# A change to a kernel

A Trainium2 kernel in raw Bass. Each change is traced through the code before it is run; then its result is given, and at the end why.

## The inputs

The reference program's inputs, by name, type and shape:

~~~text
x: float32 [6250, 256]
src: int32 [100000]
dst: int32 [100000]
edge_weight: float32 [100000]
L0_mix_W_qk: float32 [2, 256, 256]
L0_mix_b_qk: float32 [2, 256]
L0_mix_W_v: float32 [256, 256]
L0_mix_b_v: float32 [256]
L0_mix_gamma: float32 [256]
L0_mix_beta: float32 [256]
L0_ffn_gamma: float32 [256]
L0_ffn_beta: float32 [256]
L0_ffn_Wr: float32 [256, 8]
L0_ffn_br: float32 [8]
L0_ffn_W1: float32 [8, 256, 512]
L0_ffn_b1: float32 [8, 512]
L0_ffn_W2: float32 [8, 512, 256]
L0_ffn_b2: float32 [8, 256]
~~~

## The kernel

This version passes the check below. Parts that the changes do not touch are left out, as marked.

~~~python
from contextlib import ExitStack
import concourse.bass as bass
from concourse import mybir
F32 = mybir.dt.float32
BF16 = mybir.dt.bfloat16
I32 = mybir.dt.int32
U32 = mybir.dt.uint32
ALU = mybir.AluOpType
ACT = mybir.ActivationFunctionType
AX_X = mybir.AxisListType.X
P = 128
PI = 3.141592653589793
MAGIC = 12582912.0
# ... lines 14 to 16 left out
def gnn_layer(nc, x, src, dst, edge_weight, W_qk, b_qk, W_v, b_v, bn_gamma, bn_beta,
              gamma, beta, Wr, br, W1, b1, W2, b2, out):
    N, D = x.shape
    NE = src.shape[0]
    NX, _, H = W1.shape
    KB = D // P
    NT = (N + P - 1) // P
    FULL = N // P
    TAIL = N - FULL * P
    EPS = 1e-5
    EP = 125
    EL = NE // EP
    EVEN = EP - EP % 16
    BL = 200
    NB = NE // BL
# ... lines 32 to 37 left out
    BK = 16
    PB = EL // BK
    HB = 7
    HL = 80
    HP = HB * EL // HL
    HC = 9
    RC = 33
    NCH = HC + RC
    RB = 11
    PH = HL // BK
    CK = 3
# ... lines 49 to 53 left out
    LEVELS = 6
# ... lines 55 to 57 left out
    STRIDE = N + P + 22
    PASS = (N + P - 1) // P + NX
    MT = 2 * (PASS + PASS % 2)
    HALF = NX * STRIDE + P
    NR = NX + 1
    TOKEN, MEAN, DEV, GATE = D, D + 1, D + 2, D + 3
    DM = D + 6
    DC = D + 2 * NX + 2
    AVG = D + 2 * NX
# ... lines 67 to 73 stand in the diff
            return ctx.enter_context(nc.sbuf_tensor(name, shape, dt))
# ... lines 75 to 79 left out
        incl_out = incl_d[0:NB, :].rearrange("(p c) l -> p (c l)", p=EP)
# ... lines 81 to 84 left out
        send_d = dram("send_d", [2 * HALF, DM])
        first_d = dram("first_d", [N, D])
# ... lines 87 to 109 left out
        row_all = R1[:, :].rearrange("p (t d) -> p t d", t=NT)
# ... lines 111 to 135 left out
        chunk.at = early_rows.at
# ... lines 137 to 165 left out
        found_at.at = 3 * 4 * D
# ... lines 167 to 172 left out
        found_at.at = at_pick
        past_h, mask_h, picked_h = found_at(HC, BK + 1), found_at(HC, BK), found_at(HC, HREC, BK)
        assert found_at.at <= at_both
        found_at.at = at_pick
# ... lines 177 to 179 left out
        found_at.at = at_both
# ... lines 181 to 204 left out
        before = tabled(CK * P)
# ... lines 206 to 220 left out
        late = Carve(R4)
        xt = [late(4, D) for _ in range(2)]
# ... lines 223 to 239 stand in the diff
        trib = sb("trib", [P, P], BF16)
        ones = sb("ones", [P, P])
# ... lines 242 to 244 left out
        prow = sb("prow", [P, 1])
# ... lines 246 to 316 left out
        base18 = sb("base18", [P, 2 * NR])
# ... lines 318 to 320 left out
        ends_i = sb("ends_i", [1, 2 * NR], I32)
        topd = sb("topd", [P, NT])
        wexp = sb("wexp", [P, NT])
        w_a = sb("w_a", [P, NT])
        zrow = sb("zrow", [P, DM])
        ntile = sb("ntile", [P, 2, NR])
        upto = sb("upto", [P, 2 * NR])
        reglen = sb("reglen", [P, 2, NR])
        walk = sb("walk", [P, 2, 2 * NR])
        past = sb("past", [P, 2 * NR])
        entry = sb("entry", [P, 2])
        tiles12 = sb("tiles12", [P, 2])
        pairs12 = sb("pairs12", [P, 2])
        pmul = sb("pmul", [1, 2, 6])
        padd = sb("padd", [1, 6])
# ... lines 336 to 339 left out
        pairs_i = sb("pairs_i", [1, 6], I32)
        ttab = sb("ttab", [1, 2, MT], I32)
        twin_banks = [ctx.enter_context(nc.psum_tensor(f"banks{i}", [P, 1024], F32)) for i in range(4)]
        bank = [twin_banks[i // 2][:, 512 * (i % 2):512 * (i % 2) + 512] for i in range(8)]
# ... lines 344 to 349 left out
        S = {}
        for n in ("const consts tables edges keys_loaded bias_k wload xld0a xld0b xld1 xld2 xld3 xld4 xld5 xld_tail sines dve act pool pe ends_in "
# ... lines 352 to 363 stand in the diff
            return nc.Fori(lo, hi, engines=bass.OrderedEngineSet([eng.engine]), head_slot={eng.engine: 0})
# ... lines 365 to 375 left out
        def settle(eng):
            eng.sem_inc(S["dve_settled"] if eng is nc.vector else S["pool_settled"], 1)
# ... lines 378 to 385 left out
        RANGED, SUMMED, HEAD_SUMMED, TOTALLED, SPLIT, LOW_A, LOW_B, HIGH, HIST_READ, BLOCKS, PAIRED, PAIRS_READ, HEADED, FACTORS, PICKED, PLACED, GAM_IN, SCANNED, CARRIED, RESCALED, SCALED = range(1, 22)
# ... lines 387 to 392 stand in the diff
        def ranks_of(g):
# ... lines 394 to 403 left out
        def cells_view(span):
            g0, g1, _ = span
            half, at = cells_of(g0)
# ... lines 407 to 427 left out
        def over_tiles(v, nt):
            return v.rearrange("p (a d) -> p a d", a=1).broadcast_to([v.shape[0], nt, v.shape[1]])
        def half_of(q, h):
            return 2 * q - 1 + h if q else 0
        def group(q):
            return (4, P) if q else (1, TAIL)
        def first_tile(q):
            return 4 * (q - 1) if q else FULL
        BATCH = ((FULL, NT), (0, 4), (4, 8), (8, 16), (16, 32), (32, FULL))
        NG12 = FULL // 4
# ... lines 438 to 443 left out
        def _(sp):
# ... lines 445 to 498 left out
            sp.wait_ge(S["hrec_out"], 32)
            sp.wait_ge(S["edge_dve"], SCALED)
            for e in range(NX):
                if e:
                    sp.wait_ge(S["w_loaded"], 32 * e)
                sp.dma_start(w1s[:, e], W1[e].rearrange("(k p) h -> p k h", p=P)).then_inc(S["w_loaded"], 16)
                sp.dma_start(w2s[:, e], W2[e].rearrange("(k p) d -> p k d", p=P)).then_inc(S["w_loaded"], 16)
            sp.wait_ge(S["const"], 7)
            for c in range(2):
                r = c * HALF + NX * STRIDE
                sp.dma_start(send_d[r:r + P, :], zrow[:, :]).then_inc(S["zeros_out"], 16)
            sp.wait_ge(S["ngroups"], 1)
# ... lines 511 to 547 stand in the diff
            rest = sp.value_load(pairs_i[0:1, 3:4], min_val=LEAST, max_val=MT // 4)
            with loop(sp, 0, rest) as j:
                reload_tiles(half_less + j)
        @block.gpsimd
        def _(pool):
# ... lines 553 to 602 left out
            pool.sem_inc(S["tables"], 1)
# ... lines 604 to 634 left out
            pool.sem_inc(S["edge_pool"], 1)
# ... lines 636 to 647 left out
            pool.sem_inc(S["edge_pool"], 1)
            link(TSp(erec[:, :, 0], incl, sums4[0:EP, 0:1], 1.0, ALU.add, ALU.mult))
            link(TSp(hrec[:, :, 0], h_incl, sums4[0:HP, 1:2], 1.0, ALU.add, ALU.mult))
            pool.sem_inc(S["edge_pool"], 1)
# ... lines 652 to 654 left out
            pool.sem_inc(S["edge_pool"], 1)
            link(TTp(d_f, erec[:, :, 1], erec[:, :, 2], ALU.subtract))
            pool.sem_inc(S["edge_pool"], 1)
# ... lines 658 to 660 left out
            pool.sem_inc(S["edge_pool"], 1)
# ... lines 662 to 740 left out
            pool.sem_inc(S["edge_pool"], 1)
            pool.wait_ge(S["sines"], 9)
            link(TTp(rec[:, :, 3], d_f, sine, ALU.mult))
            pool.sem_inc(S["edge_pool"], 1)
# ... lines 745 to 775 left out
            pool.wait_ge(S["addrow_ok"], 1)
            pl = chain(pool, S["addparts_ok"])
            for i in range(3):
# ... lines 779 to 781 left out
                if i < 2:
                    pl(TTp(addrow, addrow, addhi, ALU.subtract))
# ... lines 784 to 803 stand in the diff
                settle(pool)
                nc.gpsimd.indirect_dma_start(
# ... lines 806 to 816 stand in the diff
                    send_back(2 * k + b, b, first_d)
# ... lines 818 to 823 stand in the diff
            for b in range(2):
                pool.wait_ge(S[f"ysc{b}"], half * 16)
# ... lines 826 to 841 left out
        def _(act):
# ... lines 843 to 1046 left out
                better(k, 5)
# ... lines 1048 to 1054 stand in the diff
            act.wait_ge(S["pe"], 5)
            nc.scalar.activation(comb[:, :, 0:D], bank[0].rearrange("p (a b) -> p a b", a=KB), ACT.Copy).then_inc(S["comb_moved"], 1)
            def norms(q, nt=4, r=P):
                act.wait_ge(S["std_need"], q + 1)
                at = first_tile(q)
                dev = row_all[0:r, at:at + nt, DEV]
                for t in range(at, at + nt):
                    last = nc.scalar.activation(squares[0:r, t - at, :], row_all[0:r, t, 0:D], ACT.Square, bias=row_all[0:r, t, MEAN:MEAN + 1], scale=-1.0,
                                                accum_out=row_all[0:r, t, DEV:DEV + 1])
                last.then_inc(S["squared"], 1)
                act.wait_ge(S["squared"], q + 1)
                nc.scalar.activation(dev, dev, ACT.Sqrt, bias=eps_sq[0:r, :], scale=(1.0 + EPS) / D).then_inc(S["std_done"], 1)
            def normed(q, nt=4, r=P):
                act.wait_ge(S["scl_ready"], q + 1)
                for t in range(nt):
# ... lines 1070 to 1086 stand in the diff
                    last = nc.scalar.activation(xmT[b][:, kb * P:(kb + 1) * P], bank[b][:, kb * P:(kb + 1) * P], ACT.Identity,
# ... lines 1088 to 1094 stand in the diff
                        act.wait_ge(S["h_psum"], i * 2 + (c // 2 + 1))
                    if c == H // P - 1:
# ... lines 1097 to 1101 left out
            def moe_step(i, b, left=3):
                if left > 2:
# ... lines 1104 to 1117 stand in the diff
                moe_step(m * 2 + j, j, 2 - j)
        @block.vector
        def _(dve):
# ... lines 1121 to 1124 left out
            own = chain(dve, S["dve_own"])
# ... lines 1126 to 1197 left out
                nc.vector.tensor_tensor_scan(incl, in_i, in_j, 0.0, ALU.add, ALU.add).then_inc(S["edge_dve"], 1)
# ... lines 1199 to 1213 left out
                nc.vector.tensor_tensor_scan(h_incl, ones[0:HP, 0:1].broadcast_to([HP, HL]), h_last, 0.0, ALU.mult, ALU.add).then_inc(S["edge_dve"], 1)
            def take_counts():
                dve.wait_ge(S["pe"], 1)
                nc.vector.tensor_copy(sums4[:, :], misc[:, 0:4]).then_inc(S["edge_dve"], 1)
# ... lines 1218 to 1228 left out
                TT(hist_lo[h], by_block(ends_lo, h * half_c, (h + 1) * half_c, P), over_tiles(col0[0:EP, 0:P], half_c), ALU.is_equal).then_inc(S["edge_dve"], 1)
# ... lines 1230 to 1233 left out
                TT(head_hi, by_block(ends_hi, PB, PB + PH, HC, HP), over_tiles(col0[0:HP, 0:HC], PH), ALU.is_equal).then_inc(S["edge_dve"], 1)
            def take_hist():
                dve.wait_ge(S["edge_pe"], HIST)
                nc.vector.tensor_copy(counted[:, :], misc[:, P:P + NCH]).then_inc(S["edge_dve"], 1)
# ... lines 1238 to 1269 left out
                nc.vector.tensor_tensor_scan(hrec[:, :, 4], h_prod, h_b, 0.0, ALU.mult, ALU.add).then_inc(S["edge_dve"], 1)
            def take_pairs():
                dve.wait_ge(S["edge_pe"], PAIR_SUMS)
                nc.vector.tensor_copy(sums3[:, :], misc[:, 4:7]).then_inc(S["edge_dve"], 1)
# ... lines 1274 to 1294 left out
                    dve.sem_inc(S["edge_dve"], 1)
# ... lines 1296 to 1323 left out
                dve.sem_inc(S["edge_dve"], 1)
# ... lines 1325 to 1341 left out
                nc.vector.tensor_tensor_scan(pair_T, ones[0:NCH, 0:1].broadcast_to([NCH, P]), misc[0:NCH, P:2 * P], 0.0, ALU.mult, ALU.add).then_inc(S["edge_dve"], 1)
# ... lines 1343 to 1351 left out
                dve.sem_inc(S["edge_dve"], 1)
# ... lines 1353 to 1450 left out
                nc.vector.tensor_copy(last16, lastw).then_inc(S["swapped"], 1)
# ... lines 1452 to 1513 left out
                nc.vector.tensor_reduce(bad[:, 5:6], over.rearrange("p b g -> p (b g)"), AX_X, ALU.add).then_inc(S["pair_dve"], 1)
# ... lines 1515 to 1541 left out
                dve.sem_inc(S["pair_dve"], 1)
# ... lines 1543 to 1554 left out
                dve.sem_inc(S["pair_dve"], 1)
# ... lines 1556 to 1638 left out
            link = own
# ... lines 1640 to 1658 stand in the diff
            dve.wait_ge(S["pe"], 3)
# ... lines 1660 to 1665 left out
            for kb in range(KB):
# ... lines 1667 to 1673 stand in the diff
            link(TT(small[:, 8:10], small[:, 8:10], bng_c[:, :], ALU.mult))
            for kb in range(KB):
                last = TS(lam[:, kb, :], lam[:, kb, :], mvl[:, kb, 0:1], small[:, 8 + kb:9 + kb], ALU.subtract, ALU.mult)
            link(last)
# ... lines 1678 to 1691 stand in the diff
            pl(TS(addrow[:, AVG:AVG + 1], addrow[:, AVG:AVG + 1], 1.0 / D, None, ALU.mult))
            dve.wait_ge(S["pe"], 6)
            nc.vector.tensor_copy(addrow[:, D:D + NX], bank[7][:, 0:NX]).then_inc(S["addrow_ok"], 1)
# ... lines 1695 to 1710 left out
            nc.vector.tensor_reduce(csum[:, :], comb[:, :, 0:D], AX_X, ALU.add).then_inc(S["comb_dve"], 1)
# ... lines 1712 to 1714 left out
            nc.vector.tensor_copy(comb[:, :, D:D + NX], bank[6][:, 0:KB * NX].rearrange("p (a e) -> p a e", a=KB)).then_inc(S["comb_dve"], 1)
# ... lines 1716 to 1739 left out
            def norm_scales(q, nt=4, r=P):
                dve.wait_ge(S["std_done"], q + 1)
                if q > 1:
                    dve.wait_ge(S["z_ready"], q - 1)
                xl(nc.vector.reciprocal(scl[0:r, q % 2, 0:nt], row_all[0:r, first_tile(q):first_tile(q) + nt, DEV]))
                STT(shift[0:r, q % 2, 0:nt], row_all[0:r, first_tile(q):first_tile(q) + nt, MEAN], -1.0, scl[0:r, q % 2, 0:nt], ALU.mult, ALU.mult)\
                    .then_inc(S["scl_ready"], 1)
            def choose(q, nt=4, r=P):
# ... lines 1748 to 1761 left out
                dve.sem_inc(S["msk_ready"], 1)
            def place_rows(q, nt=4, r=P):
                dve.wait_ge(S["rank_psum"], q + 1)
                xl(TT(slot18[0:r, 0:nt, :], bank[6][0:r, 0:nt * 2 * NR].rearrange("p (t e) -> p t e", t=nt),
                      over_tiles(base18[0:r, :], nt), ALU.add))
                TT(base18[:, :], bank[6][:, 4 * 2 * NR:5 * 2 * NR], base18[:, :], ALU.add)
                xl(TT(sel[0:r, 0:nt, :], ohb[0:r, 0:nt, :], slot18[0:r, 0:nt, :], ALU.mult))
# ... lines 1769 to 1817 stand in the diff
            def numbers_back(i, b, k):
                dve.wait_ge(S["dest_ready"], i + 1)
                at_least(dve, S[f"ysc{b}"], k * 16)
                nc.vector.tensor_copy(dest_now[b][:, :], get_now[b][:, :]).then_inc(S["back_own"], 1)
                dve.wait_ge(S["back_own"], i + 1)
            def row_again(i, b, uses):
                dve.wait_ge(S[f"xm{b}"], uses * 16 + 16)
                TS(rebuilt[b], xm[b][:, 0:D], xm[b][:, DEV:DEV + 1], xm[b][:, MEAN:MEAN + 1], ALU.mult, ALU.add)
                nc.vector.tensor_copy(gates[b][:, :], xm[b][:, GATE:GATE + 2]).then_inc(S["u_done"], 1)
# ... lines 1827 to 1831 left out
            def results(i, b, uses):
                dve.wait_ge(S["y_psum"], i + 2)
                TT(yb[b], bank[6 + b][:, 0:D], b2t[b], ALU.add).then_inc(S["y_done"], 1)
# ... lines 1835 to 1841 left out
            def with_bias(i, b, j):
                dve.wait_ge(S["hT_done"], i + 2)
                STT(blend[b], b2t[b], wsecond[b][:, :], blend[b], ALU.mult, ALU.add).then_inc(S["t_done"], 1)
            def blended(i, b, j):
                dve.wait_ge(S["t_done"], j * 2 + (b + 1))
                dve.wait_ge(S["y_psum"], i + 2)
                STT(yb[b], bank[6 + b][:, 0:D], wsecond[b][:, :], blend[b], ALU.mult, ALU.add).then_inc(S["y_done"], 1)
            def ahead(i, b, k):
                const = isinstance(i, int)
                destinations(i + 2, b, (i + 2) // 2 if const else k + 1)
# ... lines 1852 to 1870 stand in the diff
                    after(k * 2 + b, b, k)
                    results(k * 2 + b, b, k)
# ... lines 1873 to 1889 left out
        def _(pe):
# ... lines 1891 to 2108 left out
            with loop(pe, 0, n) as k:
# ... lines 2110 to 2132 left out
                turn_L(k + 1)
# ... lines 2134 to 2140 stand in the diff
                        last = tr(bank[bk][:, b * D + a * P:b * D + (a + 1) * P], src_[:, a, b * P:(b + 1) * P], ident[:, :])
            last.then_inc(S["pe"], 1)
            apply_v(n, 0)
            def values(db):
                for kb in range(KB):
# ... lines 2146 to 2157 stand in the diff
                mm(bank[3][:, NX:2 * NX], bet_c[:, kb:kb + 1].broadcast_to([P, P]), wr_s[:, kb, :], start=(kb == 0), stop=(kb == KB - 1))
# ... lines 2159 to 2165 stand in the diff
                       start=(kb == 0), stop=(kb == KB - 1))
# ... lines 2167 to 2171 left out
            for ib in range(KB):
                for kb in range(KB):
# ... lines 2174 to 2180 stand in the diff
            last.then_inc(S["pe"], 1)
# ... lines 2182 to 2191 left out
            last.then_inc(S["comb_pe"], 1)
# ... lines 2193 to 2200 left out
            def sum_pe(q, h):
                nt, r = group(q)
                j = half_of(q, h)
                if j > 2:
                    pe.wait_ge(S["x2_done"], j - 2)
                for t in range(2 * h, min(2 * h + 2, nt)):
                    into = sums[j % 3][0:r, t % 2, :]
                    mm(into, onesb[0:96, 0:r], addparts[:, :], start=True, stop=False)
                    for kb in range(KB):
                        at = (first_tile(q) + t) * P
                        last = mm(into, xnT[:, kb, at:at + r], comb[:, kb, :], start=False, stop=(kb == KB - 1))
                last.then_inc(S["x2_psum"], 1)
            def rank_pe(q):
                pe.wait_ge(S["msk_ready"], q + 1)
                mm(bank[6][:, 0:5 * 2 * NR], trib[:, :], ohb[:, :, :].rearrange("p t e -> p (t e)"), start=True, stop=False)
                for t in range(4):
# ... lines 2217 to 2239 stand in the diff
                for kb in range(KB):
                    last = tr(bank[b][:, kb * P:(kb + 1) * P], xm[b][:, kb * P:(kb + 1) * P], ident[:, :])
                last.then_inc(S["xmT_psum"], 1)
            def first_product(i, b):
                pe.wait_ge(S["xmT_done"], i + 1)
                pe.wait_ge(S["w1_own"], i + 1)
                at_least(pe, S["hT_done"], i)
                for c in range(H // P):
                    for kb in range(KB):
                        last = mm(bank[2 + 2 * b + c // 2][:, (c % 2) * P:(c % 2 + 1) * P], w1c[b][:, kb, c * P:(c + 1) * P],
                                  xmT[b][:, kb * P:(kb + 1) * P], start=(kb == 0), stop=(kb == KB - 1))
                    if c % 2:
                        last.then_inc(S["h_psum"], 1)
            def second_product(i, b):
                e = expert_of(i)
                pe.wait_ge(S["hT_done"], i + 2)
                pe.wait_ge(S["y_done"], i + 1)
                for c in range(H // P):
                    last = mm(bank[6 + b][:, 0:D], hT[b][:, c, :],
                              w2s[:, bass.ds(e, 1), c, :].rearrange("p a h -> p (a h)"),
                              start=(c == 0), stop=(c == H // P - 1))
                last.then_inc(S["y_psum"], 1)
            def moe_step(i, b, k, left=3):
                const = isinstance(i, int)
                if left > 2:
                    turn_x(i + 2, b, (i + 2) // 2 if const else k + 1)
                if left > 1 and (not const or i + 1 >= 0):
# ... lines 2267 to 2277 stand in the diff
                moe_step(m * 2 + j, j, m, 2 - j)
# ... lines 2279 to 2296 left out
~~~

## The check

Each version is built for the chip and then run in the instruction-level simulator with its race detector on. The run must end, and the outputs must be finite and agree with the reference within bounds. A version can fail by a data race, a semaphore race, a deadlock, NaN or inf, wrong values, a read of memory that it has not written, or a refusal by the build. The simulator fills memory that was never written with NaN and refuses most reads of bytes that still belong to an earlier tile.

## Change 1, to the kernel above

~~~diff
--- before.py
+++ after.py
@@ -67,7 +67,10 @@
     NXF = 4
     LEAST = ((N + P - 1) // P + 1) // 2
     EARLY = 17
-    assert NCH % CK == 0 and HC % CK == 0 and HP * HL == HB * EL and HL % BK == 0 and RC == 3 * RB and EP * EL == NE and EL % BL == 0 and TAIL and D == 2 * P and H % P == 0 and MT <= P and 4 <= EARLY < LEAST and 3 * (EARLY - 1) >= NT - 1
+    KA = 8
+    CP = 7
+    SOON = 1 + 4 * CP
+    assert NCH % CK == 0 and HC % CK == 0 and HP * HL == HB * EL and HL % BK == 0 and RC == 3 * RB and EP * EL == NE and EL % BL == 0 and TAIL and D == 2 * P and H % P == 0 and MT <= P and KA // 2 <= EARLY < LEAST and KA % 2 == 0 and (SOON - 1) * P - NX * (P - 1) >= KA * P and CP + 3 < FULL // 4 and 3 * (EARLY - 1) >= NT - 1
     ctx = ExitStack()
     with ctx:
         def sb(name, shape, dt=F32):
@@ -223,17 +226,23 @@
         squares = late(4, D)
         PT, lam = [squares[:, 2 * i:2 * i + 2, :] for i in range(2)]
         Lleft = squares[:, 3, :].rearrange("p (g n) -> p g n", g=G)
+        b2B = late(NX, D)
+        soon, soon_left, took_next = [late(NX) for _ in range(3)]
+        took, soon_entry = late(NX + 1), late(2)
+        soon_walk = late(2, NX + 1)
         moe = Carve(R2)
-        b2B = moe(NX, D)
         w1c = [moe(KB, H) for _ in range(2)]
-        xm = [moe(DM) for _ in range(2)]
         xmT = [moe(D) for _ in range(2)]
         hT = [moe(H // P, P) for _ in range(2)]
+        assert moe.at <= 4 * CP * P
+        moe.at = NT * P
+        xm = [moe(DM) for _ in range(2)]
         yb = [moe(D) for _ in range(2)]
+        b2t = [moe(D) for _ in range(2)]
         rebuilt = [moe(D) for _ in range(2)]
         firsts = [moe(D) for _ in range(2)]
-        b2t = [moe(D) for _ in range(2)]
         blend = [moe(D) for _ in range(2)]
+        assert moe.at <= NT * P + 4 * CP * P
         ident = sb("ident", [P, P])
         identb = sb("identb", [P, P], BF16)
         tri = sb("tri", [P, P])
@@ -352,12 +361,12 @@
                   "xn_ready xT_psum xT_done keys_psum ebias_ready exp_done exT_psum exT_done "
                   "mix_psum mix_acc LT_psum o1_psum W_done o2_psum Y_done Jt_own Lleft_own V_psum V_done M_psum M_done "
                   "blk_seen rows_in pos_seen recs_in found_own flds_own flds_ready taken Ot_ready scaled_rows TB_psum marks_ready Lready B_ready GT_psum GT_done Rt_ready ST_ready Y_ready D_psum D_done "
-                  "incl_out ends_out rec_out rstd_ready ngroups combT_ok comb_pe comb_dve setup_own wrg_ok x2_psum x2_done "
+                  "incl_out ends_out rec_out rstd_ready ngroups combT_ok comb_pe comb_dve merge_dve x2_psum x2_done "
                   "std_need squared std_done scl_ready z_ready msk_ready rank_psum slot_ready "
-                  "w_loaded bias_loaded ends_ready pads0 pads1 zeros_out entry_ready entry_psum tiles_ready top_sent next_sent gates_ok xt0 xt1 xm0 xm1 dest_ready back_own "
+                  "w_loaded bias_loaded early_sent soon_entry_ready soon_psum soon_ready ends_ready pads0 pads1 zeros_out entry_ready entry_psum tiles_ready top_sent next_sent gates_ok xt0 xt1 xm0 xm1 dest_ready back_own "
                   "xmT_psum xmT_done w1_own b1_loaded h_psum hT_done y_psum y_done ysc0 ysc1 "
                   "first0 first1 mixed u_done t_done wexp_need wexp_done "
-                  "ev0 ev1 ev2 ev3 abs_own onehot_ok onehot_dve row_psum rank_own placed_ok T_psum Bsum_own xstats_ok pn_ok pT_ok lamstats_ok bn_ok hits_own M_ready comb_moved addrow_ok addparts_ok parts_made dve_settled pool_settled idx_set dve_own edge_dve edge_pool edge_pe pair_dve edges_h erec_out hrec_out empty_group swap_ready swapped").split():
+                  "ev0 ev1 ev2 ev3 abs_own onehot_ok onehot_dve row_psum rank_own placed_ok T_psum Bsum_own xstats_ok hits_own M_ready comb_moved addrow_ok addparts_ok parts_made dve_settled pool_settled idx_set dve_own edge_dve edge_pool edge_pe pair_dve edges_h erec_out hrec_out empty_group swap_ready swapped").split():
             S[n] = sem("s_" + n)
         block = ctx.enter_context(nc.Block())
         def loop(eng, lo, hi):
@@ -387,6 +396,7 @@
         HEAD_IN, ENDS, HEADS, ANGLES, DIFFERED, CLAMPED, NUMBERS_OUT, PAIR_RECORDS = range(1, 9)
         HIST, BASES, PAIR_SUMS, TURNED, ROW, BACK, TURNED_BACK, OVERS, U_A, U_B, SWAPPED = range(1, 12)
         ROWS_OF, FULL_ROWS, HISTORY, SCALES, FLUSHED = range(1, 6)
+        WEIGHED, SUMMED_UP, TURNED_SUMS, LAM_STATS, NORMED, SET_UP = range(1, 7)
         PERF = 6
         LATE_COL = 3584
         half_c = PB // 2
@@ -511,37 +521,44 @@
             sp.wait_ge(S["pair_dve"], FLUSHED)
             sp.dma_start(xt[0][0:TAIL, 0, :], x[FULL * P:N, :]).then_inc(S["xt0"], 16)
             for q in range(1, NG12 + 1):
+                if q == 3:
+                    sp.wait_ge(S["parts_made"], 1)
+                    sp.dma_start(b2B, b2.rearrange("e h -> (e h)").rearrange("(o n) -> o n", o=1).broadcast_to([P, NX * D]).rearrange("p (e h) -> p e h", e=NX)).then_inc(S["bias_loaded"], 16)
                 if q > 1:
                     sp.wait_ge(S["x2_done"], half_of(q - 2, 1) + 1)
                 sp.dma_start(xt[q % 2], x[(q - 1) * GRP:q * GRP, :].rearrange("(t p) d -> p t d", p=P)).then_inc(S[f"xt{q % 2}"], 16)
-            sp.wait_ge(S["x2_psum"], 2 * NG12 + 1)
-            sp.dma_start(b2B, b2.rearrange("e h -> (e h)").rearrange("(o n) -> o n", o=1).broadcast_to([P, NX * D]).rearrange("p (e h) -> p e h", e=NX)).then_inc(S["bias_loaded"], 16)
-            def pad_region(at):
-                r = sp.value_load(ends_i[0:1, at], min_val=0, max_val=2 * HALF - P)
-                sp.dma_start(send_d[bass.ds(r, P), :], zrow[:, :]).then_inc(S["pads0"], 16)
-            sp.wait_ge(S["ends_ready"], 1)
-            for e in range(NX // 2):
-                pad_region(slice(e, e + 1))
-            sp.wait_ge(S["tiles_ready"], 1)
-            sp.wait_ge(S["zeros_out"], 16 * 2)
-            sp.wait_ge(S["pads0"], 16 * (NX // 2))
-            sp.wait_ge(S["pads1"], 16 * (NX // 2))
-            sp.wait_ge(S["top_sent"], 16 * NT)
             def load_tile(i, b):
-                r = sp.value_load(ttab[0:1, 1, bass.ds(i, 1)], min_val=0, max_val=2 * HALF - P)
+                r = sp.value_load(ttab[0:1, 1, i:i + 1] if isinstance(i, int) else ttab[0:1, 1, bass.ds(i, 1)], min_val=0, max_val=2 * HALF - P)
                 sp.dma_start(xm[b], send_d[bass.ds(r, P), :]).then_inc(S[f"xm{b}"], 16)
             def reload_tiles(done):
                 for b in range(2):
                     sp.wait_ge(S["xmT_psum"], done * 2 + (b + 1))
                     sp.wait_ge(S["u_done"], done * 2 + (b + 1))
                     load_tile(done * 2 + (b + 2), b)
+            def pad_region(at):
+                r = sp.value_load(ends_i[0:1, at], min_val=0, max_val=2 * HALF - P)
+                sp.dma_start(send_d[bass.ds(r, P), :], zrow[:, :]).then_inc(S["pads0"], 16)
+            sp.wait_ge(S["soon_ready"], 1)
+            sp.wait_ge(S["early_sent"], 16 * SOON)
             for b in range(2):
                 load_tile(b, b)
+            reload_tiles(0)
+            sp.wait_ge(S["ends_ready"], 1)
+            for e in range(NX // 2):
+                pad_region(slice(e, e + 1))
+            for done in range(1, KA // 2 - 1):
+                reload_tiles(done)
+            sp.wait_ge(S["tiles_ready"], 1)
+            sp.wait_ge(S["zeros_out"], 16 * 2)
+            sp.wait_ge(S["pads0"], 16 * (NX // 2))
+            sp.wait_ge(S["pads1"], 16 * (NX // 2))
+            sp.wait_ge(S["top_sent"], 16 * (NT - SOON))
             half_less = sp.value_load(pairs_i[0:1, 5:6], min_val=LEAST - 1, max_val=MT // 4 - 1)
-            with loop(sp, 0, NX) as k:
+            first_k = KA // 2 - 1
+            with loop(sp, first_k, first_k + NX) as k:
                 reload_tiles(k)
-                pad_region(bass.ds(k + NR, 1))
-            with loop(sp, NX, half_less) as k:
+                pad_region(bass.ds(k + (NR - first_k), 1))
+            with loop(sp, first_k + NX, half_less) as k:
                 reload_tiles(k)
             sp.wait_ge(S["pads0"], 16 * (NX // 2 + NX))
             sp.wait_ge(S["next_sent"], 16 * NT)
@@ -784,20 +801,23 @@
             pool.sem_inc(S["parts_made"], 1)
             def send_row(t, c):
                 r = P if t < FULL else TAIL
+                sent = "next_sent" if c else "early_sent" if t == FULL or t < SOON - 1 else "top_sent"
                 nc.gpsimd.indirect_dma_start(
                     out=send_d, out_offset=bass.IndirectOffsetOnAxis(ap=slot_all[0:r, t, c:c + 1], axis=0),
-                    in_=row_all[0:r, t, :], in_offset=None).then_inc(S["next_sent" if c else "top_sent"], 16)
-            for q in range(NG12 + 1):
-                pool.wait_ge(S["z_ready"], q + 1)
-                pool.wait_ge(S["slot_ready"], q + 1)
-                for t in range(first_tile(q), min(first_tile(q) + 4, NT)):
-                    send_row(t, 0)
+                    in_=row_all[0:r, t, :], in_offset=None).then_inc(S[sent], 16)
             def send_back(i, b, into):
                 pool.wait_ge(S["y_done"], i + 3)
                 settle(pool)
                 nc.gpsimd.indirect_dma_start(
                     out=into, out_offset=bass.IndirectOffsetOnAxis(ap=dest_now[b][:, :], axis=0),
                     in_=yb[b], in_offset=None, bounds_check=N - 1, oob_is_err=False).then_inc(S[f"ysc{b}"], 16)
+            for q in range(NG12 + 1):
+                if q == NG12:
+                    send_back(0, 0, first_d)
+                pool.wait_ge(S["z_ready"], q + 1)
+                pool.wait_ge(S["slot_ready"], q + 1)
+                for t in range(first_tile(q), min(first_tile(q) + 4, NT)):
+                    send_row(t, 0)
             def fetch_first(i, b, n):
                 pool.wait_ge(S["dest_ready"], i + 1)
                 at_least(pool, S["mixed"], n)
@@ -806,11 +826,7 @@
                     out=firsts[b], out_offset=None, in_=first_d,
                     in_offset=bass.IndirectOffsetOnAxis(ap=get_now[b][:, :], axis=0),
                     bounds_check=N - 1, oob_is_err=False).then_inc(S[f"first{b}"], 16)
-            pool.wait_ge(S["tiles_ready"], 1)
-            half = pool.value_load(pairs_i[0:1, 0:1], min_val=LEAST, max_val=MT // 4)
-            rest = pool.value_load(pairs_i[0:1, 4:5], min_val=LEAST - 1, max_val=MT // 4 - 1)
-            for i in range(2):
-                send_back(i, i, first_d)
+            send_back(1, 1, first_d)
             pool.wait_ge(S["gates_ok"], 1)
             for k in range(1, EARLY):
                 for b in range(2):
@@ -818,6 +834,9 @@
                     for t in range(3 * (k - 1) + 2 * b, min(3 * (k - 1) + 2 + b, NT - 1)):
                         send_row(t, 1)
             send_row(NT - 1, 1)
+            pool.wait_ge(S["tiles_ready"], 1)
+            half = pool.value_load(pairs_i[0:1, 0:1], min_val=LEAST, max_val=MT // 4)
+            rest = pool.value_load(pairs_i[0:1, 4:5], min_val=LEAST - 1, max_val=MT // 4 - 1)
             with loop(pool, EARLY, half) as k:
                 for b in range(2):
                     send_back(k * 2 + b, b, first_d)
@@ -1048,7 +1067,7 @@
             moved_GT(n)
             apply_v(n, 0)
             apply_v(n, 1)
-            act.wait_ge(S["lamstats_ok"], 1)
+            act.wait_ge(S["merge_dve"], LAM_STATS)
             nc.scalar.activation(small[:, 4:6], small[:, 6:8], ACT.Sqrt, bias=eps).then_inc(S["act"], 1)
             apply_v(n, 2)
             apply_v(n, 3)
@@ -1070,17 +1089,6 @@
                     z = row_all[0:r, first_tile(q) + t, 0:D]
                     last = nc.scalar.activation(z, z, ACT.Identity, bias=shift[0:r, q % 2, t:t + 1], scale=scl[0:r, q % 2, t:t + 1])
                 last.then_inc(S["z_ready"], 1)
-            norms(0, *group(0))
-            for q in range(NG12 + 1):
-                if q < NG12:
-                    norms(q + 1, *group(q + 1))
-                normed(q, *group(q))
-            act.wait_ge(S["ends_ready"], 1)
-            for e in range(NX // 2, NX):
-                r = act.value_load(ends_i[0:1, e:e + 1], min_val=0, max_val=2 * HALF - P)
-                act.dma_start(send_d[bass.ds(r, P), :], zrow[:, :]).then_inc(S["pads1"], 16)
-            act.wait_ge(S["wexp_need"], 1)
-            nc.scalar.activation(wexp[:, :], topd[:, :], ACT.Exp).then_inc(S["wexp_done"], 1)
             def moe_in(i, b):
                 act.wait_ge(S["xmT_psum"], i + 1)
                 for kb in range(KB):
@@ -1088,7 +1096,7 @@
                                                 bias=bet_c[:, kb:kb + 1], scale=gam_c[:, kb:kb + 1])
                 last.then_inc(S["xmT_done"], 1)
             def moe_gelu(i, b):
-                e = act.value_load(ttab[0:1, 0, bass.ds(i, 1)], min_val=0, max_val=NX - 1)
+                e = act.value_load(ttab[0:1, 0, i:i + 1] if isinstance(i, int) else ttab[0:1, 0, bass.ds(i, 1)], min_val=0, max_val=NX - 1)
                 at_least(act, S["y_psum"], i)
                 for c in range(H // P):
                     if c % 2 == 0:
@@ -1104,14 +1112,29 @@
                     moe_in(i + 2, b)
                 if left > 1 and (not isinstance(i, int) or i + 1 >= 0):
                     moe_gelu(i + 1, 1 - b)
-            act.wait_ge(S["tiles_ready"], 1)
+            norms(0, *group(0))
+            for q in range(NG12 + 1):
+                if q < NG12:
+                    norms(q + 1, *group(q + 1))
+                if q == NG12:
+                    act.wait_ge(S["soon_ready"], 1)
+                    moe_step(-2, 0)
+                normed(q, *group(q))
+            act.wait_ge(S["wexp_need"], 1)
+            nc.scalar.activation(wexp[:, :], topd[:, :], ACT.Exp).then_inc(S["wexp_done"], 1)
             act.wait_ge(S["b1_loaded"], 16)
             act.wait_ge(S["bias_loaded"], 16)
             act.sem_inc(S["hT_done"], 1)
-            for i in range(-2, 0):
+            moe_step(-1, 1)
+            act.wait_ge(S["ends_ready"], 1)
+            for e in range(NX // 2, NX):
+                r = act.value_load(ends_i[0:1, e:e + 1], min_val=0, max_val=2 * HALF - P)
+                act.dma_start(send_d[bass.ds(r, P), :], zrow[:, :]).then_inc(S["pads1"], 16)
+            for i in range(KA - 4):
                 moe_step(i, i % 2)
+            act.wait_ge(S["tiles_ready"], 1)
             m = act.value_load(pairs_i[0:1, 2:3], min_val=2 * LEAST - 1, max_val=MT // 2 - 1)
-            with loop(act, 0, m) as k:
+            with loop(act, KA // 2 - 2, m) as k:
                 for b in range(2):
                     moe_step(k * 2 + b, b)
             for j in range(2):
@@ -1640,19 +1663,19 @@
             dve.wait_ge(S["wload"], 16 * 10)
             for kb in range(KB):
                 last = TS(wrg[:, kb, :], wr_s[:, kb, :], gam_c[:, kb:kb + 1], None, ALU.mult)
-            last.then_inc(S["wrg_ok"], 1)
+            last.then_inc(S["merge_dve"], 1)
             link(nc.vector.reciprocal(rsum[:, :], ssum[:, :]))
             dve.wait_ge(S["mix_acc"], NG12 + 1)
             for kb in range(KB):
                 last = TS(Pacc[:, kb, :], Pacc[:, kb, :], rsum[:, kb:kb + 1], None, ALU.mult)
             link(last)
-            dve.sem_inc(S["pn_ok"], 1)
+            dve.sem_inc(S["merge_dve"], 1)
             pl = own
             pl(nc.vector.memset(comb[:, :, AVG:DC], 0.0))
             pl(nc.vector.memset(addparts[:, :], 0.0))
             dve.wait_ge(S["pe"], 2)
             link(nc.vector.tensor_copy(PT, bank[0].rearrange("p (a b) -> p a b", a=KB)))
-            dve.sem_inc(S["pT_ok"], 1)
+            dve.sem_inc(S["merge_dve"], 1)
             apply_m(n, 0)
             link(nc.vector.tensor_copy(wqT, bank[1].rearrange("p (a b) -> p a b", a=KB)))
             pl(nc.vector.memset(addrow[:, D + NX:DC], 0.0))
@@ -1667,7 +1690,7 @@
                 last = nc.vector.bn_aggr(mvl[:, kb, :], lamstats[:, kb, :])
             link(last)
             link(nc.vector.tensor_copy(small[:, 6:8], mvl[:, :, 1]))
-            dve.sem_inc(S["lamstats_ok"], 1)
+            dve.sem_inc(S["merge_dve"], 1)
             apply_m(n, 1)
             dve.wait_ge(S["act"], 7)
             link(nc.vector.reciprocal(small[:, 8:10], small[:, 4:6]))
@@ -1678,14 +1701,14 @@
             for kb in range(KB):
                 last = TS(bn[:, kb, :], lam[:, kb, :], bnb_c[:, kb:kb + 1], None, ALU.add)
             link(last)
-            dve.sem_inc(S["bn_ok"], 1)
+            dve.sem_inc(S["merge_dve"], 1)
             apply_m(n, 2)
             dve.wait_ge(S["pe"], 4)
             pl(nc.vector.tensor_copy(add_c[:, :], bank[3][:, 2 * NX:2 * NX + KB]))
             for kb in range(KB):
                 last = STT(comb[:, kb, D + NX:AVG], bank[3][:, 0:NX], -1.0 / D, wrg[:, kb, :], ALU.mult, ALU.add)
             pl(last)
-            dve.sem_inc(S["setup_own"], 1)
+            dve.sem_inc(S["merge_dve"], 1)
             pl(TT(brB[:, :], bank[3][:, NX:2 * NX], brB[:, :], ALU.add))
             pl(nc.vector.tensor_copy(addrow[:, 0:D], bank[2][:, 0:D]))
             pl(nc.vector.tensor_reduce(addrow[:, AVG:AVG + 1], addrow[:, 0:D], AX_X, ALU.add))
@@ -1769,49 +1792,17 @@
                 xl(nc.vector.tensor_reduce(slotf[0:r, 0:nt, :].rearrange("p t c -> p (t c)"),
                                            sel[0:r, 0:nt, :].rearrange("p t (c e) -> p (t c) e", c=2), AX_X, ALU.add))
                 nc.vector.tensor_copy(slot_all[0:r, first_tile(q):first_tile(q) + nt, :], slotf[0:r, 0:nt, :]).then_inc(S["slot_ready"], 1)
-            sum_rows(0, *group(0))
-            for q in range(NG12 + 1):
-                if q < NG12:
-                    sum_rows(q + 1, *group(q + 1))
-                norm_scales(q, *group(q))
-                if q > 0:
-                    place_rows(q - 1, *group(q - 1))
-                choose(q, *group(q))
-            dve.sem_inc(S["wexp_need"], 1)
-            place_rows(NG12, *group(NG12))
-            tl = own
-            regs = 2 * NR - 1
-            tl(TT(upto[:, :], base18[:, :], start18[:, :], ALU.subtract))
-            nc.vector.tensor_copy(ends_i[:, :], base18[0:1, :]).then_inc(S["ends_ready"], 1)
-            tl(TS(upto[:, :], upto[:, :], 1.0 / P, MAGIC, ALU.mult, ALU.add))
-            tl(TS(ntile[:, :, 0:NX], upto[:, :].rearrange("p (c e) -> p c e", c=2)[:, :, 0:NX], -MAGIC, None, ALU.add))
-            tl(nc.vector.tensor_reduce(tiles12[:, :], ntile[:, :, :], AX_X, ALU.add))
-            tl(TS(pairs12[:, :], tiles12[:, :], 0.5, MAGIC, ALU.mult, ALU.add))
-            tl(TS(pairs12[:, :], pairs12[:, :], -MAGIC, None, ALU.add))
-            tl(STT(ntile[:, :, NX], pairs12[:, :], 2.0, tiles12[:, :], ALU.mult, ALU.subtract))
-            flat = ntile[:, :, :].rearrange("p c e -> p (c e)")
-            STT(walk[:, 1, 0:regs], flat[:, 0:regs], -float(P), reglen[:, :, :].rearrange("p c e -> p (c e)")[:, 0:regs], ALU.mult, ALU.add)
-            tl(nc.vector.tensor_tensor_scan(upto[:, :], ones[:, 0:2 * NR], flat, 0.0, ALU.mult, ALU.add))
-            tl(TS(past[:, :], upto[:, :], prow[:, :], None, ALU.is_le))
-            tl(TT(walk[:, :, 0:regs], walk[:, :, 0:regs], over_tiles(past[:, 0:regs], 2), ALU.mult))
-            nc.vector.tensor_reduce(entry[:, :], walk[:, :, :], AX_X, ALU.add).then_inc(S["entry_ready"], 1)
-            tl(STT(padd[:, :], pmul[:, 0, :], pairs12[0:1, 0:1], padd[:, :], ALU.mult, ALU.add))
-            STT(pairs_i[:, :], pmul[:, 1, :], pairs12[0:1, 1:2], padd[:, :], ALU.mult, ALU.add)
-            dve.wait_ge(S["entry_psum"], 1)
-            tl(nc.vector.tensor_copy(ttab[:, :, :], bank[4][0:1, 0:2 * P].rearrange("p (c n) -> p c n", c=2)[:, :, 0:MT]))
-            dve.sem_inc(S["tiles_ready"], 1)
             def make_gates():
                 dve.wait_ge(S["wexp_done"], 1)
-                dve.wait_ge(S["top_sent"], 16 * NT)
+                dve.wait_ge(S["early_sent"], 16 * SOON)
+                dve.wait_ge(S["top_sent"], 16 * (NT - SOON))
                 w_a, w_b = row_all[:, :, GATE], row_all[:, :, GATE + 1]
                 tl(TS(topd[:, :], wexp[:, :], 1.0, None, ALU.add))
                 tl(nc.vector.reciprocal(w_a, topd[:, :]))
                 tl(TT(w_b, w_a, wexp[:, :], ALU.mult))
                 dve.sem_inc(S["gates_ok"], 1)
-            dve.wait_ge(S["bias_loaded"], 16)
-            dve.wait_ge(S["w_loaded"], 16 * 2 * NX)
             def expert_of(i):
-                return dve.value_load(ttab[0:1, 0, bass.ds(i, 1)], min_val=0, max_val=NX - 1)
+                return dve.value_load(ttab[0:1, 0, i:i + 1] if isinstance(i, int) else ttab[0:1, 0, bass.ds(i, 1)], min_val=0, max_val=NX - 1)
             def destinations(i, b, uses):
                 dve.wait_ge(S[f"xm{b}"], uses * 16 + 16)
                 nc.vector.tensor_copy(get_now[b][:, :], xm[b][:, TOKEN:TOKEN + 1]).then_inc(S["dest_ready"], 1)
@@ -1852,19 +1843,88 @@
                 expert_columns(i + 2, b)
             def after(i, b, k):
                 row_again(i + 2, b, (i + 2) // 2 if isinstance(i, int) else k + 1)
-            dve.sem_inc(S["y_done"], 2)
+            tl = own
+            regs = 2 * NR - 1
+            regions = slice(0, NX)
+            def soon_tables():
+                tl(TT(soon, base18[:, regions], start18[:, regions], ALU.subtract))
+                tl(TS(soon, soon, 1.0 - P, 1.0 / P, ALU.add, ALU.mult))
+                tl(TS(soon, soon, MAGIC, None, ALU.add))
+                tl(TS(soon_left, soon, -MAGIC, None, ALU.add))
+                tl(nc.vector.tensor_tensor_scan(soon, ones[:, regions], soon_left, 0.0, ALU.mult, ALU.add))
+                tl(TS(soon, soon, float(KA), None, ALU.min))
+                TS(soon_left, soon, -1.0, float(KA), ALU.mult, ALU.add)
+                TS(soon_walk[:, 0, regions], soon, prow[:, :], None, ALU.is_le)
+                nc.vector.tensor_copy(took[:, 0:1], soon[:, 0:1])
+                nc.vector.memset(took[:, NX:NX + 1], 0.0)
+                nc.vector.memset(soon_walk[:, 0, NX:NX + 1], 0.0)
+                TS(soon_walk[:, 1, NX:NX + 1], prow[:, :], float(P), None, ALU.mult)
+                tl(TT(took[:, 1:NX], soon[:, 1:NX], soon[:, 0:NX - 1], ALU.subtract))
+                TS(took_next, took[:, 1:NX + 1], float(P), None, ALU.mult)
+                tl(TS(soon_walk[:, 1, regions], took[:, regions], -float(P), float(STRIDE), ALU.mult, ALU.add))
+                tl(TT(soon_walk[:, 1, regions], soon_walk[:, 1, regions], soon_walk[:, 0, regions], ALU.mult))
+                nc.vector.tensor_reduce(soon_entry, soon_walk, AX_X, ALU.add).then_inc(S["soon_entry_ready"], 1)
+                tl(STT(walk[:, 1, regs:regs + 1], took[:, 0:1], float(P), walk[:, 1, regs:regs + 1], ALU.mult, ALU.add))
+                tl(TS(walk[:, 1, regs:regs + 1], walk[:, 1, regs:regs + 1], -float(KA * P), None, ALU.add))
+            def tables():
+                tl(TT(upto[:, :], base18[:, :], start18[:, :], ALU.subtract))
+                nc.vector.tensor_copy(ends_i[:, :], base18[0:1, :]).then_inc(S["ends_ready"], 1)
+                tl(TS(upto[:, :], upto[:, :], 1.0 / P, MAGIC, ALU.mult, ALU.add))
+                tl(TS(ntile[:, :, 0:NX], upto[:, :].rearrange("p (c e) -> p c e", c=2)[:, :, 0:NX], -MAGIC, None, ALU.add))
+                tl(nc.vector.tensor_reduce(tiles12[:, :], ntile[:, :, :], AX_X, ALU.add))
+                tl(TS(pairs12[:, :], tiles12[:, :], 0.5, MAGIC, ALU.mult, ALU.add))
+                tl(TS(pairs12[:, :], pairs12[:, :], -MAGIC, None, ALU.add))
+                tl(STT(ntile[:, :, NX], pairs12[:, :], 2.0, tiles12[:, :], ALU.mult, ALU.subtract))
+                flat = ntile[:, :, :].rearrange("p c e -> p (c e)")
+                STT(walk[:, 1, 0:regs], flat[:, 0:regs], -float(P), reglen[:, :, :].rearrange("p c e -> p (c e)")[:, 0:regs], ALU.mult, ALU.add)
+                tl(nc.vector.tensor_tensor_scan(upto[:, :], ones[:, 0:2 * NR], flat, 0.0, ALU.mult, ALU.add))
+                TT(walk[:, 1, regions], walk[:, 1, regions], took_next, ALU.add)
+                tl(TT(upto[:, regions], upto[:, regions], soon_left, ALU.add))
+                tl(TS(past[:, :], upto[:, :], prow[:, :], None, ALU.is_le))
+                tl(TT(walk[:, :, 0:regs], walk[:, :, 0:regs], over_tiles(past[:, 0:regs], 2), ALU.mult))
+                nc.vector.tensor_reduce(entry[:, :], walk[:, :, :], AX_X, ALU.add).then_inc(S["entry_ready"], 1)
+                tl(STT(padd[:, :], pmul[:, 0, :], pairs12[0:1, 0:1], padd[:, :], ALU.mult, ALU.add))
+                tl(STT(pairs_i[:, :], pmul[:, 1, :], pairs12[0:1, 1:2], padd[:, :], ALU.mult, ALU.add))
+            def work_on(i):
+                numbers_back(i, i % 2, i // 2)
+                ahead(i, i % 2, 0)
+                after(i, i % 2, 0)
+                results(i, i % 2, 0)
+            sum_rows(0, *group(0))
+            for q in range(NG12 + 1):
+                if q < NG12:
+                    sum_rows(q + 1, *group(q + 1))
+                norm_scales(q, *group(q))
+                if q > 0:
+                    place_rows(q - 1, *group(q - 1))
+                if q == CP + 1:
+                    soon_tables()
+                if q == CP + 2:
+                    dve.wait_ge(S["soon_psum"], 1)
+                    tl(nc.vector.tensor_copy(ttab[:, :, 0:KA], bank[7][0:1, 0:2 * P].rearrange("p (c n) -> p c n", c=2)[:, :, 0:KA]))
+                    dve.sem_inc(S["soon_ready"], 1)
+                choose(q, *group(q))
+                if q == NG12 - 1:
+                    dve.sem_inc(S["y_done"], 2)
+                    dve.wait_ge(S["w_loaded"], 16 * 2 * NX)
+                    ahead(-2, 0, 0)
+            dve.sem_inc(S["wexp_need"], 1)
+            ahead(-1, 1, 0)
+            place_rows(NG12, *group(NG12))
+            tables()
+            after(-2, 0, 0)
+            after(-1, 1, 0)
+            dve.wait_ge(S["bias_loaded"], 16)
+            work_on(0)
+            dve.wait_ge(S["entry_psum"], 1)
+            tl(nc.vector.tensor_copy(ttab[:, :, KA:MT], bank[0][0:1, 2 * P:4 * P].rearrange("p (c n) -> p c n", c=2)[:, :, KA:MT]))
+            dve.sem_inc(S["tiles_ready"], 1)
             half = dve.value_load(pairs_i[0:1, 0:1], min_val=LEAST, max_val=MT // 4)
             rest = dve.value_load(pairs_i[0:1, 4:5], min_val=LEAST - 1, max_val=MT // 4 - 1)
-            for i in range(-2, 2):
-                if i >= 0:
-                    numbers_back(i, i % 2, 0)
-                ahead(i, i % 2, 0)
-                after(i, i % 2, 0)
-                if i >= 0:
-                    results(i, i % 2, 0)
-                if i == -1:
-                    make_gates()
-            with loop(dve, 1, half) as k:
+            for i in range(1, KA - 4):
+                work_on(i)
+            make_gates()
+            with loop(dve, KA // 2 - 2, half) as k:
                 for b in range(2):
                     numbers_back(k * 2 + b, b, k)
                     ahead(k * 2 + b, b, k)
@@ -2134,7 +2194,7 @@
                 better(k, 5)
             transform(n)
             pe.wait_ge(S["wload"], 16 * 10)
-            pe.wait_ge(S["pn_ok"], 1)
+            pe.wait_ge(S["merge_dve"], SUMMED_UP)
             for src_, bk in ((Pacc, 0), (wq, 1)):
                 for a in range(KB):
                     for b in range(KB):
@@ -2146,12 +2206,12 @@
                     last = mm(bank[2][:, db * D:(db + 1) * D], PT[:, kb, db * P:(db + 1) * P], wv[:, kb, :],
                               start=(kb == 0), stop=(kb == KB - 1))
                 return last
-            pe.wait_ge(S["pT_ok"], 1)
+            pe.wait_ge(S["merge_dve"], TURNED_SUMS)
             values(0)
             apply_m(n, 0)
             values(1).then_inc(S["pe"], 1)
             apply_v(n, 1)
-            pe.wait_ge(S["wrg_ok"], 1)
+            pe.wait_ge(S["merge_dve"], WEIGHED)
             for kb in range(KB):
                 mm(bank[3][:, 0:NX], ones[:, :], wrg[:, kb, :], start=(kb == 0), stop=(kb == KB - 1))
             for kb in range(KB):
@@ -2159,7 +2219,7 @@
             apply_m(n, 1)
             apply_v(n, 2)
             apply_m(n, 2)
-            pe.wait_ge(S["bn_ok"], 1)
+            pe.wait_ge(S["merge_dve"], NORMED)
             for rb in range(KB):
                 for kb in range(KB):
                     mm(bank[3][:, 2 * NX + rb:2 * NX + rb + 1], bn[:, kb, rb * P:(rb + 1) * P], bq_c[:, kb:kb + 1],
@@ -2174,7 +2234,7 @@
                     last = mm(bank[0][:, ib * D:(ib + 1) * D], wqT[:, kb, ib * P:(ib + 1) * P], bn[:, kb, :],
                               start=(kb == 0), stop=(kb == KB - 1))
             last.then_inc(S["pe"], 1)
-            pe.wait_ge(S["setup_own"], 1)
+            pe.wait_ge(S["merge_dve"], SET_UP)
             for a in range(KB):
                 last = mm(bank[7][:, 0:NX], add_c[:, a:a + 1].broadcast_to([P, P]), comb[:, a, D + NX:AVG],
                           start=(a == 0), stop=(a == KB - 1))
@@ -2217,23 +2277,8 @@
                     last = mm(bank[6][:, (t + 1) * 2 * NR:5 * 2 * NR].rearrange("p (t e) -> p t e", e=2 * NR), onesb[:, :],
                               ohb[:, t:t + 1, :].broadcast_to([P, 4 - t, 2 * NR]), start=False, stop=(t == 3))
                 last.then_inc(S["rank_psum"], 1)
-            sum_pe(0, 0)
-            sum_pe(1, 0)
-            sum_pe(1, 1)
-            for q in range(NG12 + 1):
-                if q + 2 <= NG12:
-                    sum_pe(q + 2, 0)
-                if q + 2 <= NG12:
-                    sum_pe(q + 2, 1)
-                rank_pe(q)
-            pe.wait_ge(S["entry_ready"], 1)
-            for c in range(2):
-                last = tr(bank[4][0:1, c * P:(c + 1) * P], entry[:, c:c + 1], ident[:, :])
-            last.then_inc(S["entry_psum"], 1)
-            pe.wait_ge(S["tiles_ready"], 1)
-            pe.wait_ge(S["w_loaded"], 16 * 2 * NX)
             def expert_of(i):
-                return pe.value_load(ttab[0:1, 0, bass.ds(i, 1)], min_val=0, max_val=NX - 1)
+                return pe.value_load(ttab[0:1, 0, i:i + 1] if isinstance(i, int) else ttab[0:1, 0, bass.ds(i, 1)], min_val=0, max_val=NX - 1)
             def turn_x(i, b, uses):
                 pe.wait_ge(S[f"xm{b}"], uses * 16 + 16)
                 at_least(pe, S["xmT_done"], i - 1)
@@ -2267,11 +2312,38 @@
                     first_product(i + 1, 1 - b)
                 if not const or i >= 0:
                     second_product(i, b)
+            def turn_entries(of, into):
+                for c in range(2):
+                    last = tr(into[0:1, c * P:(c + 1) * P], of[:, c:c + 1], ident[:, :])
+                return last
+            sum_pe(0, 0)
+            sum_pe(1, 0)
+            sum_pe(1, 1)
+            for q in range(NG12 + 1):
+                if q + 2 <= NG12:
+                    sum_pe(q + 2, 0)
+                if q + 2 <= NG12:
+                    sum_pe(q + 2, 1)
+                if q == NG12:
+                    pe.wait_ge(S["x2_done"], half_of(NG12, 1) + 1)
+                    moe_step(-2, 0, 0)
+                rank_pe(q)
+                if q == CP + 1:
+                    pe.wait_ge(S["soon_entry_ready"], 1)
+                    turn_entries(soon_entry, bank[7]).then_inc(S["soon_psum"], 1)
+            pe.wait_ge(S["w_loaded"], 16 * 2 * NX)
+            pe.sem_inc(S["y_psum"], 1)
+            moe_step(-1, 1, 0)
+            pe.wait_ge(S["slot_ready"], NG12 + 1)
+            pe.wait_ge(S["soon_ready"], 1)
+            moe_step(0, 0, 0)
+            pe.wait_ge(S["entry_ready"], 1)
+            turn_entries(entry, bank[0][:, 2 * P:4 * P]).then_inc(S["entry_psum"], 1)
+            for i in range(1, KA - 4):
+                moe_step(i, i % 2, 0)
+            pe.wait_ge(S["tiles_ready"], 1)
             m = pe.value_load(pairs_i[0:1, 2:3], min_val=2 * LEAST - 1, max_val=MT // 2 - 1)
-            pe.sem_inc(S["y_psum"], 1)
-            for i in range(-2, 0):
-                moe_step(i, i % 2, 0)
-            with loop(pe, 0, m) as k:
+            with loop(pe, KA // 2 - 2, m) as k:
                 for b in range(2):
                     moe_step(k * 2 + b, b, k)
             for j in range(2):
~~~

### Trace

1. Hunks in order.
 - Constants KA=8, CP=7, SOON=29, with a wider assert.
 - Carving: b2B and the `soon*` tables go to R4. w1c/xmT/hT sit at R2 offset 0; xm/yb/b2t/rebuilt/firsts/blend sit at R2 offset NT*P.
 - Semaphores: setup semaphores merge into `merge_dve`; new are `early_sent`, `soon_entry_ready`, `soon_psum`, `soon_ready`.
 - SP: early b2B load, tiles 0..7 loaded early, pads moved.
 - Pool: `early_sent` split, send_back(0) and send_back(1) moved up.
 - ACT: moe_step(-2) inside the norm loop, steps 0..3 unrolled, loop from 2.
 - DVE: soon_tables, tables, work_on, ttab in two parts, gates later.
 - PE: soon entries to bank[7], final entries to `bank[0][:, 2 * P:4 * P]`, steps unrolled.

2. `merge_dve`: increments in DVE order are wrg 1, Pacc 2, PT 3, lamstats 4, bn 5, comb 6. The names are WEIGHED..SET_UP = 1..6. The completion-attached first increment is followed by linked instructions before the second. Each wait matches its producer.

3. Carve sizes: D=256, and banks 2..5 hold c//2 for two b, which suggests H=512. Then w1c 2048 + xmT 512 + hT 1024 = 3584 = 4*CP*P, an exact fit. The upper part is xm 524 + five pairs of 512 = 3084, under 3584. The R4 total and R4's earlier tenants are in left-out lines.

4. Does R2 still hold xnT? The offsets suit columns 0..3583 of kb=0 and kb=1, which belong to groups 1..7. `soon_psum` follows rank_pe(8), itself after sum_pe(10). TensorE matmuls complete in program order, so all reads of groups 1..7 are over. SP and ACT wait `soon_ready`, and DVE itself waited `soon_psum`. The overlay is ordered.

5. Early rows: tiles 0..27 and the tail make 29 sends on `early_sent`; the rest is NT-29 on `top_sent`. Both waits are for the full totals. soon_tables runs at q=8 after place_rows(7), so base18 covers exactly these rows. The assert gives 28*128 - NX*127 >= 1024, so eight full tiles exist. The rounding needs start18 to carry about -63.5, which also makes the old ceiling in tables() right; its line is left out.

6. Table arithmetic. With T the clipped running sum and C the sum of ntile, region e's late tiles begin at position KA + C[e-1] - T[e-1]; `upto += soon_left` gives that. The row sum is p*P + took[0]*P - KA*P + sum over j<e of (STRIDE - n_j*P + took[j+1]*P) = e*STRIDE + (took[e] + p - begin)*P. This is correct, and for the pad region T=KA cancels. In the soon table, row = e*STRIDE + (p - T[e-1])*P. Unlinked writes are each followed by a chained one before their reader.

7. Trip counts. SP loads 0,1, then reload_tiles(0..2) gives 2..7, and the loop from 3 loads 8 on. `k + (NR - first_k)` at k=3 gives NR, as before. PE and DVE run steps to 3, ACT runs 0..3, and all loops start at k=2, i=4. These agree.

8. Deadlock? DVE at q=NG12-1 waits xm0 >= 16. SP needs `soon_ready` and `early_sent`, both from q<=9. PE at q=NG12 waits x2_done 2*NG12+1, supplied by sum_rows(NG12) at DVE's q=NG12-1. Its moe_step(-2) gives xmT_psum 1, for which ACT waits, and rank_pe(NG12) follows. Pool's send_back(0) wants y_done 3, from results(0), which needs tile 2: SP loads it at u_done 1, after tables(). work_on(3) needs ysc1 >= 16, from send_back(1), which precedes Pool's wait for gates_ok. No cycle appears.

9. Does any early step read b2B before `bias_loaded`? ahead(-2) and ahead(-1) now precede that wait. The body of expert_columns is left out. But results(i) reads b2t[b] after ahead(i), so a copy there for tile i+2 would already spoil tile i. This does not support a fault.

10. bank[7] for the soon entries: its last reader was the addrow copy, before soon_entry_ready in DVE order. The next PE write, second_product(1,1), follows PE's `soon_ready` wait. bank[6]: PE waits slot_ready NG12+1 before second_product(0,0). Both are closed.

11. bank[0] for the final entries: who else is in it? PE moe_step(0,0,0) runs turn_x(2,0), writing `bank[0][:, 0:256]` and raising xmT_psum to 3. Then come first_product(1,1), which needs xmT_done 2, and second_product(0,0), which needs hT_done 2. Next is `turn_entries(entry, bank[0][:, 2 * P:4 * P])`, preceded only by the entry_ready wait. On ACT, hT_done 2 comes from moe_gelu(0) in moe_step(-1,1). Only afterwards do the pads and moe_step(0,0) run; its moe_in(2,0) waits xmT_psum 3 and reads `bank[0][:, 0:256]` in partitions 0..127. The wait that would order them is xmT_done 3. PE has asked only for 2, and entry_ready came from DVE's tables() with no link to moe_in(2). So a PE write into bank 0 (output partition 0, first quadrant) and an ACT read of the same bank and quadrant are unordered.

12. Do disjoint columns save it? The Trainium skill's PSUM page says two engines on the same bank and 32-partition quadrant collide even at different addresses, and that the guard must go by bank × quadrant. Columns 256..511 are the same 2 KiB bank as 0..255, so it is not closed.

13. The reader side of the same bank. DVE copies ttab from `bank[0][0:1, 2 * P:4 * P]` after entry_psum and after results(0). PE goes on to moe_step(1) and then turn_x(4,0), which writes bank 0 after xm0 >= 48 and xmT_done 3. SP loads tile 4 on u_done 3, which row_again(2) raises before that copy. Steps 1 and 2 up to turn_x(4) need y_done 2 and w1_own 3 at most, all before the copy. PE does not wait tiles_ready until step 3 has ended. A second unordered pair on bank 0 results, and DVE's copy can also meet moe_in(2)'s read. The old code used bank[4], with all of PE's MoE work behind tiles_ready.

14. Weighing: table arithmetic, counts, overlays and progress close on the printed lines. The open fault is bank 0, shared by PE, ACT and DVE without a semaphore between. It is met first at the final entry transposes, against ACT's moe_in(2). Bytes are disjoint, so values would come out right if the detector looked only at bytes; that is the remaining doubt. The forecast is a data race as a PSUM bank conflict.

Verdict before the run: it fails with a data race (chance of passing: 40 in 100).

### Result

The version failed with a data race.

~~~text
PsumBankConflict: PSUM bank conflict (core 0): PE WRITE(banks0) and the earlier Activation READ(banks0) both use PSUM bank 0, partitions 0-31, and nothing orders them: the earlier instruction is Activation instruction #402 and engine PE is only synchronized with Activation instructions through #396.
Prior Instruction I-2644 : ACT Activation out=[dt.float32@R2_set+2176:[[12544, 128], [1, 128]]] in=[dt.float32@banks0_set+128:[[1024, 128], [1, 128]], dt.float32@bet_c_set+1:[[2, 128], [1, 1]], dt.float32@gam_c_set+1:[[2, 128], [1, 1]], 0] func=ActivationFunctionType.Identity  update:S[s_xmT_done]++1
Current Instruction I-6918 :  PE Matmult wait:S[s_entry_ready]>=1 out=[dt.float32@banks0_set+256:[[1024, 1], [1, 128]]] in=[dt.float32@ident_set:[[128, 128], [1, 128]], dt.float32@entry_set:[[2, 128], [1, 1]]] start_tensor_calc=True stop_tensor_calc=True is_transpose=True tile_size=(128, 32) tile_position=(0, 0) 
~~~

## Trying a fix

Step 11 found it: I-6918 is the first final-entry transpose (`banks0_set+256`), and I-2644, Activation #402, is `moe_in(2, 0)`'s `kb=1` read (`banks0_set+128`). PE knows Activation only through #396. Step 13's pair, DVE's copy against `turn_x(4, 0)`, is mended too.

~~~diff
--- before.py
+++ after.py
@@ -2339,8 +2339,10 @@
             moe_step(0, 0, 0)
             pe.wait_ge(S["entry_ready"], 1)
+            pe.wait_ge(S["xmT_done"], 3)
             turn_entries(entry, bank[0][:, 2 * P:4 * P]).then_inc(S["entry_psum"], 1)
             for i in range(1, KA - 4):
+                if i == 2:
+                    pe.wait_ge(S["tiles_ready"], 1)
                 moe_step(i, i % 2, 0)
-            pe.wait_ge(S["tiles_ready"], 1)
             m = pe.value_load(pairs_i[0:1, 2:3], min_val=2 * LEAST - 1, max_val=MT // 2 - 1)
             with loop(pe, KA // 2 - 2, m) as k:
~~~

`xmT_done` 3 puts ACT's read before the transposes and, through `entry_psum`, before DVE's copy; `tiles_ready` puts that copy before `turn_x(4, 0)`. Count 4 needs `turn_x(3, 1)`, after the wait. ACT reaches 3 without the transposes, and DVE reaches the copy from `work_on(0)`, so no cycle appears. The remaining risk is a hidden fault, such as an overlay in R4, whose earlier tenants are not printed. Chance of passing: 82 in 100.

The patched version passed the check.

The pass bears out that a wait for `xmT_done` 3 removes the reported conflict. Step 13's pair never appeared in a message, and no run tested the moved `tiles_ready` alone. The patch cures the fault: both waits order accesses to bank 0 that collide by rule. It gives up the overlap of the final transposes with `moe_in(2, 0)`, and of `turn_x(4, 0)` with DVE's table copy. The patched version was not run on a chip.

## Why change 1 failed

The rule, from the Trainium skill's PSUM page, is that accesses by two engines are kept apart by bank and quadrant. Before the change the final transposes had `bank[4]`, and all MoE work on PE followed `tiles_ready`.

On a chip, accesses that overlap in time can go wrong: the page gives `PSUM_COLLISION`, status 1004 and wrong data for the reader, for disjoint columns too.

The trace in hindsight. Steps 11 and 12 decided it. The result settles step 14's doubt whether the detector looks only at bytes: it counts banks and partitions. Steps 5 and 9 rested partly on left-out lines (`start18`, `expert_columns`), and step 3 left the R4 total open. The patched version's pass supports these in the simulator.

To carry over. When a write into PSUM is moved in among work that used to start after it, list every engine's accesses to that bank and quadrant, not just to those columns, and for each pair from two different engines find the semaphore waits, direct or through a third engine, that order one before the other.
